# A change to a kernel

A Trainium2 kernel in Tile for eight cores. Each change is traced through the code before it is run; then its result is given, and at the end why.

## The inputs

From the reference program:

~~~python
kernel_name = 'mk_cond_seq_d2_seqx_r4_787b85'
~~~

The reference program's inputs, by name, type and shape, before any split over the cores:

~~~text
x: bfloat16 [2, 1024, 288]
cond_1152: bfloat16 [2, 288]
L0_cond_W_qkv: bfloat16 [288, 864]
L0_cond_b_qkv: bfloat16 [864]
L0_cond_W_proj: bfloat16 [288, 288]
L0_cond_b_proj: bfloat16 [288]
L0_cond_W_fc1: bfloat16 [288, 1152]
L0_cond_b_fc1: bfloat16 [1152]
L0_cond_W_fc2: bfloat16 [1152, 288]
L0_cond_b_fc2: bfloat16 [288]
L0_cond_W_ada: bfloat16 [288, 1728]
L0_cond_b_ada: bfloat16 [1728]
L1_cond_w_adaln: bfloat16 [288, 1728]
L1_cond_b_adaln: bfloat16 [1728]
L1_cond_w_qkv: bfloat16 [288, 864]
L1_cond_b_qkv: bfloat16 [864]
L1_cond_w_proj: bfloat16 [288, 288]
L1_cond_b_proj: bfloat16 [288]
L1_cond_w_gate: bfloat16 [288, 4]
L1_cond_w1: bfloat16 [4, 288, 1152]
L1_cond_b1: bfloat16 [4, 1152]
L1_cond_w2: bfloat16 [4, 1152, 288]
L1_cond_b2: bfloat16 [4, 288]
~~~

## The kernel

This version passes the check below.

~~~python
import concourse.bass as bass
import concourse.tile as tile
from concourse import mybir
from concourse.libnrt import PhysicalAddress, logical_to_physical_core_id
from concourse.masks import make_identity
F32 = mybir.dt.float32
F16 = mybir.dt.float16
BF16 = mybir.dt.bfloat16
ACTF = mybir.ActivationFunctionType
OP = mybir.AluOpType
AX = mybir.AxisListType
PSUM = bass.MemoryType.PSUM
SHIFT = 30.0
QS = 18 ** -0.5
KV_V = 512
KV_W = 512 + 304
GELU = ACTF.Gelu_apprx_tanh
LOOK = 2
def input_shard_spec():
    return {"x": ("core_a", ("core_b", "hbm"), None), "cond_1152": ("core_a", None)}
def chip_peers(arm):
    node = arm.node_id_4
    base = arm.logical % 128 - arm.logical % 8
    addr = [PhysicalAddress.from_phys(logical_to_physical_core_id(base + r, node, trn_type="TRN2"))
            for r in range(8)]
    return arm.logical % 8, addr
def kk(k):
    return 97 if k == 2 else 96
def kernel(tc, ins, outs):
    nc = tc.nc
    with tc.tile_pool(name="w", bufs=1) as W, tc.tile_pool(name="act", bufs=1) as A, \
            tc.tile_pool(name="tmp", bufs=3) as T, \
            tc.tile_pool(name="ps_s", bufs=2, space=PSUM) as PS, \
            tc.tile_pool(name="ps_o", bufs=1, space=PSUM) as PO, \
            tc.tile_pool(name="ps_m", bufs=2, space=PSUM) as PM:
        with tc.manual_schedule(engines={mybir.EngineType.PE, mybir.EngineType.Activation}):
            Kernel(tc, nc, ins, outs[0], W, A, T, PS, PO, PM).run()
class Kernel:
    def __init__(self, tc, nc, ins, out, W, A, T, PS, PO, PM):
        self.tc, self.nc, self.ins, self.out = tc, nc, ins, out
        self.W, self.A, self.T, self.PS, self.PO, self.PM = W, A, T, PS, PO, PM
        self.gate_dep = None
        self.last_gelu = None
    def mps(self, dt=F32, n=512):
        return self.PM.tile([128, n], dt, name="ps_m", tag="m")
    def order(self, later, earlier, sync=False):
        self.tc.add_manual_dep(
            later.ins, earlier.ins.name,
            mybir.DependencyInfo(mybir.DependencyClass.Sync if sync else mybir.DependencyClass.NoSync,
                                 mybir.DependencyReason.DATA), reason="order")
    def dma(self, eng, out, in_):
        d = eng.dma_start(out=out, in_=in_)
        if self.gate_dep is not None:
            self.order(d, self.gate_dep, sync=True)
        return d
    def load_aug(self, eng, name, w, b, n, tag=None):
        t = self.W.tile([97, 3, n], BF16, name=name, tag=tag or name)
        self.dma(eng, t[0:96, :, :], w.rearrange("(k p) n -> p k n", p=96))
        self.dma(eng, t[96:97, 2, :], b)
        return t
    def load_qkv(self, l, w, b, engs):
        self.dma(engs[0], self.qkv_w[l][0:96], w.rearrange("(k p) n -> p k n", p=96))
        self.dma(engs[1], self.qkv_w[l][96:97, 2, 576:864], b[None, 576:864])
        with self.nc.allow_non_contiguous_dma(reason="16 short runs per bias row"):
            for i in range(2):
                self.dma(engs[1], self.wqk[l][96:97, 2, i, :, :].rearrange("p q (h d) -> p (q h) d", d=32)[:, :, 0:18],
                         b[None, 288 * i:288 * (i + 1)].rearrange("o (h d) -> o h d", d=18))
    def clear_qk(self, l, eng):
        w = self.wqk[l]
        eng.memset(w[:], 0.0)
        for i, v in enumerate((-SHIFT / QS, 1.0)):
            eng.memset(w[96:97, 2, i, :, :].rearrange("p q (h d) -> p (q h) d", d=32)[:, :, 18:19], v)
    def pad_qk(self, l, engs):
        w, src = self.wqk[l], self.qkv_w[l]
        for n, (i, q) in enumerate((i, q) for i in range(2) for q in range(4)):
            engs[n % len(engs)].tensor_copy(
                w[0:96, :, i, q, :].rearrange("p k (h d) -> p k h d", d=32)[:, :, :, 0:18],
                src[0:96, :, i * 288 + q * 72:i * 288 + (q + 1) * 72].rearrange("p k (h d) -> p k h d", d=18))
    def act_set_exp(self):
        p = self.nc.scalar.preload_act_table_set("exp_and_others")
        if self.last_gelu is not None:
            self.order(p, self.last_gelu)
    def ln(self, src, xh):
        nc, T = self.nc, self.T
        st = T.tile([128, 6], F32, name="st", tag="st")
        mv = T.tile([128, 2], F32, name="mv", tag="mv")
        rs = T.tile([128, 1], F32, name="rs", tag="rs")
        nc.vector.bn_stats(st[:], src)
        nc.vector.bn_aggr(mv[:], st[:])
        nc.vector.tensor_scalar(rs[:], mv[:, 1:2], 1e-6, None, OP.add)
        nc.gpsimd.tensor_tensor(rs[:], rs[:], self.mhalf[:], OP.pow)
        nc.vector.tensor_scalar(xh, src, mv[:, 0:1], rs[:], OP.subtract, OP.mult)
    def transpose_mod(self, xh, hT, ss, o, act_help=False):
        nc = self.nc
        ps = self.PM.tile([96, 3, 128], F16, name="ps_t", tag="m")
        for c in range(3):
            nc.tensor.transpose(ps[:, c, :], xh[:, c * 96:(c + 1) * 96], self.ident[:])
        for c in range(3):
            if c == 1 and act_help:
                nc.scalar.activation(hT[0:96, c, :], ps[:, c, :], ACTF.Identity,
                                     bias=ss[:, o + c:o + c + 1], scale=ss[:, o + 3 + c:o + 4 + c])
            else:
                nc.vector.tensor_scalar(hT[0:96, c, :], ps[:, c, :],
                                        ss[:, o + 3 + c:o + 4 + c], ss[:, o + c:o + c + 1], OP.mult, OP.add)
    def warm(self, n):
        ps = self.mps()
        for _ in range(n):
            self.nc.tensor.matmul(ps[:], lhsT=self.zero[:, 0:128], rhs=self.zero[:], start=True, stop=True)
    def new_hT(self, name):
        t = self.A.tile([97, 3, 128], F16, name=name)
        self.nc.vector.memset(t[96:97, 2, :], 1.0)
        return t
    def ada_cols(self, l, o):
        nc = self.nc
        w = self.ada_w[l]
        ss = self.ss[l]
        ps = self.mps()
        for jj in range(2):
            j = jj + o // 2
            for c in range(3):
                for k in range(3):
                    nc.tensor.matmul(ps[0:96, jj * 3 + c:jj * 3 + c + 1],
                                     lhsT=w[0:kk(k), k, j * 288 + c * 96:j * 288 + c * 96 + 96],
                                     rhs=self.sc[0:kk(k), k:k + 1], start=(k == 0), stop=(k == 2))
        nc.vector.tensor_copy(ss[:, o:o + 3], ps[0:96, 0:3])
        nc.vector.tensor_scalar(ss[:, o + 3:o + 6], ps[0:96, 3:6], 1.0, None, OP.add)
    def ada_gate(self, l, j):
        nc = self.nc
        ps = self.mps()
        for k in range(3):
            nc.tensor.matmul(ps[:, 0:288], lhsT=self.scb[0:kk(k), k, :],
                             rhs=self.ada_w[l][0:kk(k), k, j * 288:(j + 1) * 288], start=(k == 0), stop=(k == 2))
        gt = self.W.tile([128, 288], F32, name="g%d_%d" % (l, j), tag="g1" if (l, j) == (1, 5) else "g")
        nc.vector.tensor_copy(gt[:], ps[:, 0:288])
        return gt
    def k_proj(self, l, t, hT, eng=None):
        nc = self.nc
        ps = self.mps()
        for q in range(4):
            for k in range(3):
                nc.tensor.matmul(ps[:, q * 128:(q + 1) * 128], lhsT=self.wqk[l][0:kk(k), k, 1, q, :],
                                 rhs=hT[0:kk(k), k, :], start=(k == 0 and q == 0), stop=(k == 2),
                                 skip_group_check=True)
        if eng is nc.scalar:
            nc.scalar.copy(self.kv[l][t][0][:, 0:512], ps[:])
        else:
            nc.vector.tensor_copy(self.kv[l][t][0][:, 0:512], ps[:])
    def v_proj(self, l, t, hT):
        nc = self.nc
        ps = self.mps()
        for k in range(3):
            nc.tensor.matmul(ps[:, 0:288], lhsT=hT[0:kk(k), k, :], rhs=self.qkv_w[l][0:kk(k), k, 576:864],
                             start=(k == 0), stop=(k == 2))
        nc.vector.tensor_copy(self.kv[l][t][0][:, KV_V:].rearrange("p (h d) -> p h d", d=19)[:, :, 0:18],
                              ps[:, 0:288].rearrange("p (h d) -> p h d", d=18))
    def q_proj(self, l, t, hT, act_help):
        nc = self.nc
        ps = self.mps()
        for q in range(4):
            for k in range(3):
                nc.tensor.matmul(ps[:, q * 128:(q + 1) * 128], lhsT=self.wqk[l][0:kk(k), k, 0, q, :],
                                 rhs=hT[0:kk(k), k, :], start=(k == 0 and q == 0), stop=(k == 2),
                                 skip_group_check=True)
        for j in range(4):
            r = slice(32 * j, 32 * j + 32)
            dst, src = self.qm[t][r, j, :, :], ps[r, :].rearrange("p (q n) -> p q n", n=128)
            if j % 2 and act_help:
                nc.scalar.copy(dst, src)
            else:
                nc.vector.tensor_copy(dst, src)
    def exchange(self, l, ts):
        tc = self.tc
        recv = [self.kv[l][t][j] for j in range(1, 4) for t in ts]
        with tc.collective(replica_groups=[list(range(8))], shared_outs=[t[:] for t in recv], sems=4) as cc:
            passed = cc.remote_sem_update_broadcast(cc.sems[3]).ins
            for arm in tc.SwitchCoreId([mybir.EngineType.Pool], n=512):
                r, addr = chip_peers(arm)
                for j in range(1, 4):
                    pa = addr[r - r % 4 + (r - j) % 4]
                    for t in ts:
                        cc.remote_dma(self.kv[l][t][j][:], self.kv[l][t][0][:], remote_sem=cc.sems[j - 1],
                                      pid=pa.pnc, routing_id=pa.rid, dma_engine_mask=0xffff)
            for j in range(1, 4):
                cc.wait_inc(cc.sems[j - 1], 16 * len(ts), acquire=[self.kv[l][t][j][:] for t in ts])
            cc.wait_inc(cc.sems[3], passed.remote_sem_inc(), acquire=[self.kv[l][ts[-1]][3][:]])
    def S(self, u):
        nc = self.nc
        l, qt, q, keys = self.units[u]
        sp = self.PS.tile([128, 2, 512], F32, name="s_ps", tag="s")
        for i, (j, kt) in enumerate(keys):
            nc.tensor.matmul(sp[:, i, :], lhsT=self.kv[l][kt][j][:, q * 128:(q + 1) * 128],
                             rhs=self.qm[qt][:, :, q, :], start=True, stop=True)
        pt = self.T.tile([128, 2, 512], BF16, name="pt", tag="pt", bufs=3)
        nc.scalar.activation(pt[:], sp[:], ACTF.Exp, scale=QS)
        self.pts[u] = pt
    def PV(self, u):
        nc = self.nc
        l, qt, q, keys = self.units[u]
        pt = self.pts.pop(u)
        n = self.seen.get((l, qt), 0)
        if n == 0:
            self.o_ps[l, qt] = self.PO.tile([128, 512], F32, name="o_ps%d" % qt, tag="o%d" % qt)
        o = self.o_ps[l, qt]
        last = None
        for jh in range(4):
            h = 4 * q + jh
            for i, (j, kt) in enumerate(keys):
                last = nc.tensor.matmul(
                    o[:, h * 19:(h + 1) * 19], lhsT=pt[:, i, jh * 128:(jh + 1) * 128],
                    rhs=self.kv[l][kt][j][:, KV_V + h * 19:KV_V + (h + 1) * 19],
                    start=(n == 0 and jh == 0 and i == 0), stop=(n >= 12 and i == 1), skip_group_check=True)
        self.seen[l, qt] = n + 1
        return last
    def attn_out(self, l, t, xres, xo, wp):
        nc = self.nc
        ov = self.o_ps[l, t][:, 0:304].rearrange("p (h d) -> p h d", d=19)
        rec = self.T.tile([128, 16], F32, name="rec", tag="rec")
        osb = self.T.tile([128, 288], F16, name="osb", tag="osb")
        nc.vector.reciprocal(rec[:], ov[:, :, 18])
        nc.vector.tensor_tensor(osb[:].rearrange("p (h d) -> p h d", d=18), ov[:, :, 0:18],
                                rec[:, :, None].to_broadcast([128, 16, 18]), OP.mult)
        yield 1
        oT = self.oT[l][t]
        ps = self.PM.tile([72, 4, 128], F16, name="ps_t", tag="m")
        for c in range(4):
            nc.tensor.transpose(ps[:, c, :], osb[:, c * 72:(c + 1) * 72], self.ident[:])
        nc.vector.tensor_copy(oT[0:72, :, :], ps[:])
        yield 1
        ps = self.mps()
        for c in range(4):
            n = 73 if c == 3 else 72
            nc.tensor.matmul(ps[:, 0:288], lhsT=oT[0:n, c, :], rhs=wp()[0:n, c, :], start=(c == 0), stop=(c == 3))
        nc.vector.tensor_tensor(xo[:], ps[:, 0:288], xres, OP.add)
    def norm_T(self, src, hT, ss, o, fast):
        xh = self.T.tile([128, 288], F16, name="xh", tag="xh")
        self.ln(src, xh[:])
        if fast:
            self.warm(2)
        yield 1 if fast else 3
        self.transpose_mod(xh[:], hT, ss, o, fast)
        yield 1
    def fc1_group(self, ps, w1, chunks, hT):
        nc = self.nc
        for i, c in enumerate(chunks):
            for k in range(3):
                nc.tensor.matmul(ps[:, i * 128:(i + 1) * 128], lhsT=w1[0:kk(k), k, c * 128:(c + 1) * 128],
                                 rhs=hT[0:kk(k), k, :], start=(k == 0 and i % 4 == 0), stop=(k == 2),
                                 skip_group_check=True)
    def fc2(self, w2, b2, hm, ps):
        nc = self.nc
        nc.tensor.matmul(ps[:, 0:288], lhsT=self.ones[:], rhs=b2[:], start=True, stop=False)
        for c in range(9):
            nc.tensor.matmul(ps[:, 0:288], lhsT=hm[:, c, :], rhs=w2[:, c, :], start=False, stop=(c == 8))
    def chain0(self, t):
        nc, A, T = self.nc, self.A, self.T
        x2 = A.tile([128, 288], F32, name="x2_%d" % t)
        yield from self.attn_out(0, t, self.xt[:, t, :], x2, lambda: self.G["wp0"])
        h2T = self.new_hT("h2T0_%d" % t)
        yield from self.norm_T(x2[:], h2T, self.ss[0], 6, t == 1)
        hm = T.tile([128, 9, 128], F16, name="hm", tag="hm", bufs=1)
        if t == 0:
            for g in range(3):
                ps = self.mps()
                self.fc1_group(ps, self.fc1, range(3 * g, 3 * g + 3), h2T)
                nc.vector.tensor_copy(hm[:, 3 * g:3 * g + 3, :], ps[:, 0:384].rearrange("p (c n) -> p c n", n=128))
                yield 1
            self.last_gelu = nc.scalar.activation(hm[:], hm[:], GELU)
        else:
            for g in range(3):
                ps = self.mps()
                self.fc1_group(ps, self.fc1, range(3 * g, 3 * g + 3), h2T)
                self.last_gelu = nc.scalar.activation(hm[:, 3 * g:3 * g + 3, :],
                                                      ps[:, 0:384].rearrange("p (c n) -> p c n", n=128), GELU)
        self.act_set_exp()
        yield 1
        ps = self.mps()
        self.fc2(self.w2g, self.b2g, hm, ps)
        x3 = A.tile([128, 288], F32, name="x3_%d" % t)
        nc.vector.tensor_tensor(x3[:], ps[:, 0:288], x2[:], OP.add)
        self.x3[t] = x3
        hT = self.new_hT("hT1_%d" % t)
        yield from self.norm_T(x3[:], hT, self.ss[1], 0, t == 1)
        self.k_proj(1, t, hT, nc.scalar if t == 1 else nc.vector)
        yield 1
        self.v_proj(1, t, hT)
        self.exchange(1, [t])
        yield 1
        self.q_proj(1, t, hT, True)
        yield 1
    def gating(self, hT):
        nc, T = self.nc, self.T
        lg = T.tile([128, 4], F32, name="lg", tag="lg")
        ps = self.mps()
        for k in range(3):
            nc.tensor.matmul(ps[:, 0:4], lhsT=hT[0:96, k, :], rhs=self.L1["gate"][:, k, :],
                             start=(k == 0), stop=(k == 2))
        nc.vector.tensor_copy(lg[:], ps[:, 0:4])
        cnt = T.tile([128, 4], F32, name="cnt", tag="cnt")
        cmp = T.tile([128, 4, 4], F32, name="cmp", tag="cmp")
        for j in range(4):
            lj = lg[:, j:j + 1]
            if j > 0:
                nc.vector.tensor_tensor(cmp[:, j, 0:j], lj.to_broadcast([128, j]), lg[:, 0:j], OP.is_gt)
            nc.vector.tensor_tensor(cmp[:, j, j:4], lj.to_broadcast([128, 4 - j]), lg[:, j:4], OP.is_ge)
        nc.vector.tensor_reduce(cnt[:], cmp[:].rearrange("p j e -> p e j"), AX.X, OP.add)
        sel = T.tile([128, 4], F32, name="sel", tag="sel")
        nc.vector.tensor_scalar(sel[:], cnt[:], 2.5, None, OP.is_lt)
        sl = T.tile([128, 4], F32, name="sl", tag="sl")
        nc.vector.tensor_tensor(sl[:], sel[:], lg[:], OP.mult)
        sm = T.tile([128, 1], F32, name="sm", tag="sm")
        nc.vector.tensor_reduce(sm[:], sl[:], AX.X, OP.add)
        d = T.tile([128, 4], F32, name="d", tag="d")
        nc.vector.tensor_scalar(d[:], lg[:], 2.0, sm[:], OP.mult, OP.subtract)
        nc.scalar.activation(d[:], d[:], ACTF.Tanh, scale=0.5)
        nc.vector.tensor_scalar(d[:], d[:], 0.5, 0.5, OP.mult, OP.add)
        cw = T.tile([128, 4], F32, name="cw", tag="cw")
        nc.vector.tensor_tensor(cw[:], d[:], sel[:], OP.mult)
        return cw
    def chain1(self, t, tail):
        nc, A, T, L1 = self.nc, self.A, self.T, self.L1
        x4 = A.tile([128, 288], F32, name="x4_%d" % t)
        yield from self.attn_out(1, t, self.x3[t][:], x4, lambda: self.G["wp1"])
        h2T = self.new_hT("h2T1_%d" % t)
        yield from self.norm_T(x4[:], h2T, self.ss[1], 6, tail)
        hm = T.tile([128, 36, 128], F16, name="hmall", tag="hmall", bufs=1)
        acc = A.tile([128, 288], F32, name="acc%d" % t)
        cw = None
        def out_expert(e):
            ps = self.mps()
            self.fc2(L1["w2"][e], L1["b2"][e], hm[:, 9 * e:9 * e + 9, :], ps)
            if e == 0:
                nc.vector.tensor_scalar(acc[:], ps[:, 0:288], cw[:, 0:1], None, OP.mult)
            else:
                nc.vector.scalar_tensor_tensor(acc[:], ps[:, 0:288], cw[:, e:e + 1], acc[:], OP.mult, OP.add)
        def group(ps, g, n):
            for i in range(n):
                c = g * n + i
                if c < 36:
                    self.fc1_group(ps[:, i * 128:(i + 1) * 128], L1["w1"][c // 9], [c % 9], h2T) if False else None
            flat = [g * n + i for i in range(n) if g * n + i < 36]
            for i, c in enumerate(flat):
                for k in range(3):
                    nc.tensor.matmul(ps[:, i * 128:(i + 1) * 128],
                                     lhsT=L1["w1"][c // 9][0:kk(k), k, (c % 9) * 128:(c % 9 + 1) * 128],
                                     rhs=h2T[0:kk(k), k, :], start=(k == 0 and i % 4 == 0), stop=(k == 2),
                                     skip_group_check=True)
            return flat
        if tail:
            done = 0
            for g in range(5):
                ps = self.PS.tile([128, 1024], F32, name="s_ps", tag="s")
                flat = group(ps, g, 8)
                self.last_gelu = nc.scalar.activation(
                    hm[:, flat[0]:flat[-1] + 1, :],
                    ps[:, 0:128 * len(flat)].rearrange("p (c n) -> p c n", n=128), GELU)
                if g == 0:
                    cw = self.gating(h2T)
                if g >= 2:
                    out_expert(g - 2)
                yield 1
            out_expert(3)
        else:
            cw = self.gating(h2T)
            hp = hm
            for g in range(9):
                ps = self.mps()
                flat = group(ps, g, 4)
                nc.vector.tensor_copy(hp[:, 4 * g:4 * g + 4, :], ps[:].rearrange("p (c n) -> p c n", n=128))
                yield 1
            for e in range(4):
                self.last_gelu = nc.scalar.activation(hm[:, 9 * e:9 * e + 9, :], hp[:, 9 * e:9 * e + 9, :], GELU)
            self.act_set_exp()
            yield 1
            for e in range(4):
                out_expert(e)
                yield 1
        fin = A.tile([128, 288], BF16, name="fin%d" % t)
        nc.vector.tensor_tensor(acc[:], acc[:], self.G["g1"][:], OP.mult)
        nc.vector.tensor_tensor(fin[:], acc[:], x4[:], OP.add)
        fall = A.tile([128, 8, 288], BF16, name="fall%d" % t)
        with self.tc.collective(replica_groups=[list(range(8))], shared_outs=[fall[:]], sems=1) as cc:
            inc = cc.remote_dma_broadcast_einops(fall[:], fin[:], remote_sem=cc.sems[0], repeat="R p f -> S p R f")
            cc.wait_inc(cc.sems[0], inc, acquire=[fall[:]])
        of = self.out.rearrange("b (r t p) c -> p (b r) t c", t=2, p=128)
        nc.sync.dma_start(out=of[:, :, t, :], in_=fall[:])
        yield 1
    def b2_rows(self, name):
        t = self.W.tile([128, 288], BF16, name=name)
        self.nc.gpsimd.memset(t[:], 0.0)
        return t
    def run(self):
        tc, nc, ins, W, A, T = self.tc, self.nc, self.ins, self.W, self.A, self.T
        p0, p1 = "L0_cond_", "L1_cond_"
        c_col = W.tile([96, 3], BF16, name="c_col")
        xt = self.xt = A.tile([128, 2, 288], BF16, name="xt")
        ada0 = W.tile([97, 3, 1728], BF16, name="ada0")
        self.ada_w = [ada0]
        self.qkv_w = [W.tile([97, 3, 864], BF16, name="qkv%d" % l) for l in range(2)]
        self.wqk = [W.tile([97, 3, 2, 4, 128], BF16, name="wqk%d" % l) for l in range(2)]
        self.ss = [W.tile([96, 12], F32, name="ss%d" % l) for l in range(2)]
        self.zero = W.tile([128, 512], F16, name="zero")
        self.mhalf = W.tile([128, 1], F32, name="mhalf")
        self.sc = W.tile([97, 3], F16, name="sc")
        self.qm = [A.tile([128, 4, 4, 128], F16, name="qm%d" % t) for t in range(2)]
        self.ident = W.tile([128, 128], F16, name="ident")
        ident_f = W.tile([128, 128], F32, name="ident_f")
        wa = ins[p0 + "W_ada"].rearrange("(k p) n -> p k n", p=96)
        nc.sync.dma_start(out=xt[:], in_=ins["x"][0].rearrange("(t p) c -> p t c", p=128))
        with nc.allow_non_contiguous_dma(reason="tiny"):
            nc.scalar.dma_start(out=c_col[:], in_=ins["cond_1152"][0].rearrange("(k p) -> p k", p=96))
        nc.sync.dma_start(out=ada0[0:96, :, 0:576], in_=wa[:, :, 0:576])
        nc.scalar.dma_start(out=ada0[96:97, 2, :], in_=ins[p0 + "b_ada"][None, :])
        self.act_set_exp()
        nc.vector.memset(self.zero[:], 0.0)
        nc.vector.memset(self.mhalf[:], -0.5)
        nc.vector.memset(self.sc[:], 1.0)
        make_identity(nc, ident_f[:])
        hT = [self.new_hT("hT0_%d" % t) for t in range(2)]
        self.clear_qk(0, nc.vector)
        self.load_qkv(0, ins[p0 + "W_qkv"], ins[p0 + "b_qkv"], [nc.sync, nc.sync])
        nc.sync.dma_start(out=ada0[0:96, :, 576:1728], in_=wa[:, :, 576:1728])
        nc.vector.tensor_copy(self.ident[:], ident_f[:])
        self.warm(8)
        xh = [T.tile([128, 288], F16, name="xh", tag="xh") for t in range(2)]
        self.ln(xt[:, 0, :], xh[0][:])
        ex = W.tile([96, 3], F32, name="ex")
        nc.scalar.activation(ex[:], c_col[:], ACTF.Exp, scale=-1.0)
        nc.vector.tensor_scalar(ex[:], ex[:], 1.0, None, OP.add)
        nc.vector.reciprocal(ex[:], ex[:])
        nc.vector.tensor_tensor(self.sc[0:96, :], ex[:], c_col[:], OP.mult)
        self.ln(xt[:, 1, :], xh[1][:])
        for t in range(2):
            nc.gpsimd.memset(self.qm[t][:], 0.0)
        self.ada_cols(0, 0)
        self.pad_qk(0, [nc.vector])
        for t in range(2):
            self.transpose_mod(xh[t][:], hT[t], self.ss[0], 0, True)
        self.scb = W.tile([97, 3, 128], F16, name="scb")
        nc.gpsimd.tensor_copy(self.scb[:], self.sc[:, :, None].to_broadcast([97, 3, 128]))
        self.kv = [[[A.tile([128, KV_W], F16, name="kv%d_%d_%d" % (l, t, j)) for j in range(4)]
                    for t in range(2)] for l in range(2)]
        for l in range(2):
            for t in range(2):
                nc.gpsimd.memset(self.kv[l][t][0][:, KV_V:], 1.0)
        self.oT = [[A.tile([73, 4, 128], F16, name="oT%d_%d" % (l, t)) for t in range(2)] for l in range(2)]
        for l in range(2):
            for t in range(2):
                nc.gpsimd.memset(self.oT[l][t][:], 1.0)
        self.ones = W.tile([128, 128], F16, name="ones")
        nc.gpsimd.memset(self.ones[:], 1.0)
        def load_proj(eng, l, w, b):
            t = W.tile([73, 4, 288], BF16, name="proj%d" % l, tag="proj")
            nc.gpsimd.memset(t[:], 0.0)
            self.dma(eng, t[0:72], w.rearrange("(k p) n -> p k n", p=72))
            self.dma(eng, t[72:73, 3, :], b)
            return t
        proj = [load_proj(nc.sync, 0, ins[p0 + "W_proj"], ins[p0 + "b_proj"][None, :])]
        self.fc1 = self.load_aug(nc.sync, "fc1", ins[p0 + "W_fc1"], ins[p0 + "b_fc1"][None, :], 1152)
        fc2 = W.tile([128, 9, 288], BF16, name="fc2")
        self.dma(nc.sync, fc2[:], ins[p0 + "W_fc2"].rearrange("(k p) n -> p k n", p=128))
        b2_0 = self.b2_rows("b2_0")
        self.dma(nc.sync, b2_0[0:1, :], ins[p0 + "b_fc2"][None, :])
        L1 = self.L1 = {}
        G = self.G = {}
        self.x3 = [None, None]
        self.w2g = W.tile([128, 9, 288], F16, name="w2g")
        self.b2g = W.tile([128, 288], F16, name="b2g")
        def fold_gate(l, g):
            wp = W.tile([73, 4, 288], F16, name="wp%d" % l)
            for c in range(4):
                nc.gpsimd.tensor_tensor(wp[:, c, :], proj[l][:, c, :], g[0:73, :], OP.mult)
            return wp
        def hook_load(last):
            self.gate_dep = last
            w = W.tile([97, 3, 1728], BF16, name="ada1")
            self.dma(nc.sync, w[0:96], ins[p1 + "w_adaln"].rearrange("(k p) n -> p k n", p=96))
            self.dma(nc.sync, w[96:97, 2, :], ins[p1 + "b_adaln"][None, :])
            self.ada_w.append(w)
            self.clear_qk(1, nc.gpsimd)
            self.load_qkv(1, ins[p1 + "w_qkv"], ins[p1 + "b_qkv"], [nc.sync, nc.sync])
            proj.append(load_proj(nc.sync, 1, ins[p1 + "w_proj"], ins[p1 + "b_proj"][None, :]))
            L1["gate"] = W.tile([96, 3, 4], BF16, name="wgate")
            self.dma(nc.sync, L1["gate"][:], ins[p1 + "w_gate"].rearrange("(k p) n -> p k n", p=96))
            L1["w1"], L1["w2"], L1["b2"] = [], [], []
            for e in range(4):
                L1["w1"].append(self.load_aug(nc.sync, "w1_%d" % e, ins[p1 + "w1"][e], ins[p1 + "b1"][e:e + 1], 1152))
                t = W.tile([128, 9, 288], BF16, name="w2_%d" % e)
                self.dma(nc.sync, t[:], ins[p1 + "w2"][e].rearrange("(k p) n -> p k n", p=128))
                L1["w2"].append(t)
                b2 = self.b2_rows("b2_1_%d" % e)
                self.dma(nc.sync, b2[0:1, :], ins[p1 + "b2"][e:e + 1])
                L1["b2"].append(b2)
        def gate_msa0(last):
            G["wp0"] = fold_gate(0, self.ada_gate(0, 2))
        def gate_mlp0(last):
            g = self.ada_gate(0, 5)
            nc.gpsimd.tensor_tensor(self.b2g[:], b2_0[:], g[:], OP.mult)
            for c in range(9):
                nc.gpsimd.tensor_tensor(self.w2g[:, c, :], fc2[:, c, :], g[:], OP.mult)
        def pad1(last):
            self.pad_qk(1, [nc.gpsimd])
        def gate_msa1(last):
            G["wp1"] = fold_gate(1, self.ada_gate(1, 2))
        def gate_mlp1(last):
            G["g1"] = self.ada_gate(1, 5)
        U = self.units = []
        quads = range(4)
        own0 = [(0, 0), (0, 1)]
        U += [(0, 0, q, own0) for q in quads] + [(0, 1, q, own0) for q in quads]
        for qt in range(2):
            U += [(0, qt, q, [(j, 0), (j, 1)]) for j in range(1, 4) for q in quads]
        A0, A1 = [(0, 0), (1, 0)], [(2, 0), (3, 0)]
        B0, B1 = [(0, 1), (1, 1)], [(2, 1), (3, 1)]
        U += [(1, 0, q, ks) for ks in (A0, A1) for q in quads]
        U += [(1, 1, q, A0) for q in quads]
        U += [(1, 0, q, ks) for ks in (B0, B1) for q in quads]
        U += [(1, 1, q, ks) for ks in (A1, B0, B1) for q in quads]
        self.pts, self.seen, self.o_ps = {}, {}, {}
        N = len(U)
        hooks = {1: hook_load, 5: lambda last: self.ada_cols(0, 6), 7: gate_msa0, 9: gate_mlp0, 14: pad1,
                 15: lambda last: self.ada_cols(1, 0), 17: lambda last: self.ada_cols(1, 6), 33: gate_msa1,
                 41: gate_mlp1}
        c00, c01 = self.chain0(0), self.chain0(1)
        c10, c11 = self.chain1(0, False), self.chain1(1, True)
        plan = [[c00, 19, 1], [c01, 31, 2], [c10, 51, 2]]
        need = {32: c00, 40: c01}
        self.k_proj(0, 0, hT[0])
        self.q_proj(0, 0, hT[0], True)
        self.k_proj(0, 1, hT[1], nc.scalar)
        self.S(0)
        self.S(1)
        self.v_proj(0, 0, hT[0])
        self.v_proj(0, 1, hT[1])
        self.exchange(0, [0, 1])
        self.q_proj(0, 1, hT[1], False)
        ahead = 2
        for u in range(N):
            while ahead < min(N, u + 3):
                if ahead in need:
                    if u < ahead - 1:
                        break
                    for _ in need[ahead]:
                        pass
                self.S(ahead)
                ahead += 1
            last = self.PV(u)
            if u in hooks:
                hooks[u](last)
            for st in plan:
                if u >= st[1]:
                    for _ in range(st[2]):
                        st[1] = u
                        d = next(st[0], None)
                        if d is None:
                            st[1] = N
                            break
                        if d > 1:
                            st[1] = u + d
                            break
        for c in (c10, c11):
            for _ in c:
                pass
~~~

## The check

Each version is built for the chip and then run in the instruction-level simulator with its race detector on. The run must end, and the outputs must be finite and agree with the reference within bounds. A version can fail by a data race, a semaphore race, a deadlock, NaN or inf, wrong values, a read of memory that it has not written, or a refusal by the build. The simulator fills memory that was never written with NaN and refuses most reads of bytes that still belong to an earlier tile. Tile gives a tile its slot at its first write; tiles of one tag take their slots in the order in which the code first writes them, while other ready work may be reordered; a deadlock over slots is found when the kernel is built. The race detector takes semaphore waits and drains, with what follows from them, as order. Queue order serves between TensorE's matmuls and transposes, except in the row-tile case below; on another engine it does not order a compute instruction's write after an earlier compute instruction's read, whatever the distance. It also counts as data races, when nothing orders them, two engines on one PSUM bank and 32-partition quadrant, reads included; two matmuls from different row tiles of one tiling mode into one bank and quadrant; and two Pool instructions in which different Q7 cores both read or both write the same 16 partitions, the cores being counted from each operand's start partition. A wait on an engine's compute instruction covers its earlier compute instructions. Most reads of SBUF or PSUM bytes last written under another tensor's name are refused, padding included.

## Change 1, to the kernel above

~~~diff
--- before.py
+++ after.py
@@ -33,7 +33,8 @@
             tc.tile_pool(name="ps_s", bufs=2, space=PSUM) as PS, \
             tc.tile_pool(name="ps_o", bufs=1, space=PSUM) as PO, \
             tc.tile_pool(name="ps_m", bufs=2, space=PSUM) as PM:
-        with tc.manual_schedule(engines={mybir.EngineType.PE, mybir.EngineType.Activation}):
+        with tc.manual_schedule(engines={mybir.EngineType.PE, mybir.EngineType.Activation, mybir.EngineType.DVE,
+                                        mybir.EngineType.Pool}):
             Kernel(tc, nc, ins, outs[0], W, A, T, PS, PO, PM).run()
 class Kernel:
     def __init__(self, tc, nc, ins, out, W, A, T, PS, PO, PM):
@@ -80,7 +81,7 @@
         p = self.nc.scalar.preload_act_table_set("exp_and_others")
         if self.last_gelu is not None:
             self.order(p, self.last_gelu)
-    def ln(self, src, xh):
+    def ln_stats(self, src):
         nc, T = self.nc, self.T
         st = T.tile([128, 6], F32, name="st", tag="st")
         mv = T.tile([128, 2], F32, name="mv", tag="mv")
@@ -89,12 +90,16 @@
         nc.vector.bn_aggr(mv[:], st[:])
         nc.vector.tensor_scalar(rs[:], mv[:, 1:2], 1e-6, None, OP.add)
         nc.gpsimd.tensor_tensor(rs[:], rs[:], self.mhalf[:], OP.pow)
-        nc.vector.tensor_scalar(xh, src, mv[:, 0:1], rs[:], OP.subtract, OP.mult)
-    def transpose_mod(self, xh, hT, ss, o, act_help=False):
-        nc = self.nc
+        return mv, rs
+    def ln_apply(self, src, xh, mr):
+        self.nc.vector.tensor_scalar(xh, src, mr[0][:, 0:1], mr[1][:], OP.subtract, OP.mult)
+    def transposes(self, xh):
         ps = self.PM.tile([96, 3, 128], F16, name="ps_t", tag="m")
         for c in range(3):
-            nc.tensor.transpose(ps[:, c, :], xh[:, c * 96:(c + 1) * 96], self.ident[:])
+            self.nc.tensor.transpose(ps[:, c, :], xh[:, c * 96:(c + 1) * 96], self.ident[:])
+        return ps
+    def modulate(self, ps, hT, ss, o, act_help):
+        nc = self.nc
         for c in range(3):
             if c == 1 and act_help:
                 nc.scalar.activation(hT[0:96, c, :], ps[:, c, :], ACTF.Identity,
@@ -130,7 +135,7 @@
         for k in range(3):
             nc.tensor.matmul(ps[:, 0:288], lhsT=self.scb[0:kk(k), k, :],
                              rhs=self.ada_w[l][0:kk(k), k, j * 288:(j + 1) * 288], start=(k == 0), stop=(k == 2))
-        gt = self.W.tile([128, 288], F32, name="g%d_%d" % (l, j), tag="g1" if (l, j) == (1, 5) else "g")
+        gt = self.W.tile([128, 288], F32, name="g%d_%d" % (l, j), tag="g%d%d" % (l, j))
         nc.vector.tensor_copy(gt[:], ps[:, 0:288])
         return gt
     def k_proj(self, l, t, hT, eng=None):
@@ -233,11 +238,12 @@
         nc.vector.tensor_tensor(xo[:], ps[:, 0:288], xres, OP.add)
     def norm_T(self, src, hT, ss, o, fast):
         xh = self.T.tile([128, 288], F16, name="xh", tag="xh")
-        self.ln(src, xh[:])
+        mr = self.ln_stats(src)
+        self.ln_apply(src, xh[:], mr)
         if fast:
             self.warm(2)
         yield 1 if fast else 3
-        self.transpose_mod(xh[:], hT, ss, o, fast)
+        self.modulate(self.transposes(xh[:]), hT, ss, o, fast)
         yield 1
     def fc1_group(self, ps, w1, chunks, hT):
         nc = self.nc
@@ -393,7 +399,7 @@
         p0, p1 = "L0_cond_", "L1_cond_"
         c_col = W.tile([96, 3], BF16, name="c_col")
         xt = self.xt = A.tile([128, 2, 288], BF16, name="xt")
-        ada0 = W.tile([97, 3, 1728], BF16, name="ada0")
+        ada0 = W.tile([97, 3, 1728], BF16, name="ada0", tag="ada")
         self.ada_w = [ada0]
         self.qkv_w = [W.tile([97, 3, 864], BF16, name="qkv%d" % l) for l in range(2)]
         self.wqk = [W.tile([97, 3, 2, 4, 128], BF16, name="wqk%d" % l) for l in range(2)]
@@ -403,7 +409,6 @@
         self.sc = W.tile([97, 3], F16, name="sc")
         self.qm = [A.tile([128, 4, 4, 128], F16, name="qm%d" % t) for t in range(2)]
         self.ident = W.tile([128, 128], F16, name="ident")
-        ident_f = W.tile([128, 128], F32, name="ident_f")
         wa = ins[p0 + "W_ada"].rearrange("(k p) n -> p k n", p=96)
         nc.sync.dma_start(out=xt[:], in_=ins["x"][0].rearrange("(t p) c -> p t c", p=128))
         with nc.allow_non_contiguous_dma(reason="tiny"):
@@ -414,27 +419,29 @@
         nc.vector.memset(self.zero[:], 0.0)
         nc.vector.memset(self.mhalf[:], -0.5)
         nc.vector.memset(self.sc[:], 1.0)
-        make_identity(nc, ident_f[:])
+        make_identity(nc, self.ident[:])
         hT = [self.new_hT("hT0_%d" % t) for t in range(2)]
         self.clear_qk(0, nc.vector)
         self.load_qkv(0, ins[p0 + "W_qkv"], ins[p0 + "b_qkv"], [nc.sync, nc.sync])
         nc.sync.dma_start(out=ada0[0:96, :, 576:1728], in_=wa[:, :, 576:1728])
-        nc.vector.tensor_copy(self.ident[:], ident_f[:])
-        self.warm(8)
+        self.warm(9)
+        nc.gpsimd.memset(self.qm[0][:], 0.0)
         xh = [T.tile([128, 288], F16, name="xh", tag="xh") for t in range(2)]
-        self.ln(xt[:, 0, :], xh[0][:])
         ex = W.tile([96, 3], F32, name="ex")
         nc.scalar.activation(ex[:], c_col[:], ACTF.Exp, scale=-1.0)
+        mr0 = self.ln_stats(xt[:, 0, :])
         nc.vector.tensor_scalar(ex[:], ex[:], 1.0, None, OP.add)
         nc.vector.reciprocal(ex[:], ex[:])
         nc.vector.tensor_tensor(self.sc[0:96, :], ex[:], c_col[:], OP.mult)
-        self.ln(xt[:, 1, :], xh[1][:])
+        mr1 = self.ln_stats(xt[:, 1, :])
+        self.ln_apply(xt[:, 0, :], xh[0][:], mr0)
+        self.ln_apply(xt[:, 1, :], xh[1][:], mr1)
+        nc.gpsimd.memset(self.qm[1][:], 0.0)
+        self.pad_qk(0, [nc.vector])
+        self.ada_cols(0, 0)
+        pt0 = [self.transposes(xh[t][:]) for t in range(2)]
         for t in range(2):
-            nc.gpsimd.memset(self.qm[t][:], 0.0)
-        self.ada_cols(0, 0)
-        self.pad_qk(0, [nc.vector])
-        for t in range(2):
-            self.transpose_mod(xh[t][:], hT[t], self.ss[0], 0, True)
+            self.modulate(pt0[t], hT[t], self.ss[0], 0, True)
         self.scb = W.tile([97, 3, 128], F16, name="scb")
         nc.gpsimd.tensor_copy(self.scb[:], self.sc[:, :, None].to_broadcast([97, 3, 128]))
         self.kv = [[[A.tile([128, KV_W], F16, name="kv%d_%d_%d" % (l, t, j)) for j in range(4)]
@@ -443,13 +450,9 @@
             for t in range(2):
                 nc.gpsimd.memset(self.kv[l][t][0][:, KV_V:], 1.0)
         self.oT = [[A.tile([73, 4, 128], F16, name="oT%d_%d" % (l, t)) for t in range(2)] for l in range(2)]
-        for l in range(2):
-            for t in range(2):
-                nc.gpsimd.memset(self.oT[l][t][:], 1.0)
         self.ones = W.tile([128, 128], F16, name="ones")
-        nc.gpsimd.memset(self.ones[:], 1.0)
         def load_proj(eng, l, w, b):
-            t = W.tile([73, 4, 288], BF16, name="proj%d" % l, tag="proj")
+            t = W.tile([73, 4, 288], BF16, name="proj%d" % l)
             nc.gpsimd.memset(t[:], 0.0)
             self.dma(eng, t[0:72], w.rearrange("(k p) n -> p k n", p=72))
             self.dma(eng, t[72:73, 3, :], b)
@@ -472,7 +475,7 @@
             return wp
         def hook_load(last):
             self.gate_dep = last
-            w = W.tile([97, 3, 1728], BF16, name="ada1")
+            w = W.tile([97, 3, 1728], BF16, name="ada1", tag="ada")
             self.dma(nc.sync, w[0:96], ins[p1 + "w_adaln"].rearrange("(k p) n -> p k n", p=96))
             self.dma(nc.sync, w[96:97, 2, :], ins[p1 + "b_adaln"][None, :])
             self.ada_w.append(w)
@@ -517,7 +520,7 @@
         U += [(1, 1, q, ks) for ks in (A1, B0, B1) for q in quads]
         self.pts, self.seen, self.o_ps = {}, {}, {}
         N = len(U)
-        hooks = {1: hook_load, 5: lambda last: self.ada_cols(0, 6), 7: gate_msa0, 9: gate_mlp0, 14: pad1,
+        hooks = {1: lambda last: self.ada_cols(0, 6), 2: gate_msa0, 3: gate_mlp0, 4: hook_load, 14: pad1,
                  15: lambda last: self.ada_cols(1, 0), 17: lambda last: self.ada_cols(1, 6), 33: gate_msa1,
                  41: gate_mlp1}
         c00, c01 = self.chain0(0), self.chain0(1)
@@ -533,6 +536,10 @@
         self.v_proj(0, 1, hT[1])
         self.exchange(0, [0, 1])
         self.q_proj(0, 1, hT[1], False)
+        for l in range(2):
+            for t in range(2):
+                nc.gpsimd.memset(self.oT[l][t][:], 1.0)
+        nc.gpsimd.memset(self.ones[:], 1.0)
         ahead = 2
         for u in range(N):
             while ahead < min(N, u + 3):
~~~

### Trace

1. The hunks in order.
 - `manual_schedule` gains DVE and Pool.
 - `ln` splits into `ln_stats` (tags st, mv, rs) and `ln_apply`.
 - `transpose_mod` splits into `transposes` (PM tag "m", two slots) and `modulate`.
 - Gate tiles get their own tags, g02, g05, g12 and g15.
 - `norm_T` uses the split helpers.
 - `ada0` takes tag "ada".
 - `ident_f` is dropped and `make_identity` writes the F16 `ident`.
 - `warm` goes from 8 to 9, and the prologue is reordered with `qm` memsets between the statistics.
 - The `oT` and `ones` memsets leave their place; the two `proj` tiles stop sharing a slot.
 - `ada1` takes tag "ada".
 - Hooks become 1 `ada_cols(0,6)`, 2 `gate_msa0`, 3 `gate_mlp0`, 4 `hook_load`.
 - The `oT` and `ones` memsets reappear after the last prologue `q_proj`.

2. Fixed order on four engines. Can it close a cycle? PE, Activation, DVE and Pool now all follow the text. If every wait points to an earlier line, the text itself is a valid serial order. Only a slot whose older tile is still used on a later line can break that. The tags therefore have to be walked.

3. Tag "m", two slots, in the prologue. `warm(9)` takes the first, `ada_cols(0, 0)` the second. `pt0[0]` takes the first once the warm matmuls end. `pt0[1]` takes the second once both DVE reads of the ada columns end. Those reads, `nc.vector.tensor_copy(ss[:, o:o + 3], ps[0:96, 0:3])` and the add after it, stand before the transposes in the text. Two tiles are live and two slots exist. `k_proj(0, 0, ...)` then waits for `modulate(pt0[0], ...)`, which is also earlier. Inside the generators each "m" tile is filled and drained between two yields, so interleaved chains never hold one across a step.

4. Tags of the T pool, three slots. In the prologue `mr0` and `mr1` are both live, two of three; `xh` likewise. In `norm_T` `mv` and `rs` are consumed by `ln_apply` before any yield. `xh` lives across one yield, and at most two chains overlap. `pt` has three slots: `S(2)` is emitted before `PV(0)`, so units 0, 1 and 2 are live. At u=30, `ahead` is 32, which is in `need`, and 30 < 31 breaks; at u=31 `c00` is drained first and `S(32)`, `S(33)` follow, with at most units 31 to 33 live. That fits.

5. Tag "hm", one slot. `c00` is exhausted at u=31 before `S(32)`, and `c01` starts at u=31 in the plan loop, after that. The last read of the first `hm`, in `fc2`, therefore precedes the first write of the second. "hmall": `c11` runs only after `c10` in the final loop. Tags o0 and o1: units 8 to 19 finish query tile 0, and `attn_out` runs right after PV(19); layer 1 opens o0 at unit 32. The o1 tile of layer 0 finishes at unit 31; its next opening is PV(40), and `need[40]` drains `c01` before S(40).

6. Tag "ada", one slot, the riskiest sharing. Who reads `ada0` last? Reads are `ada_cols(0, 0)` in the prologue, `ada_cols(0, 6)` at u=1, `ada_gate(0, 2)` at u=2, `ada_gate(0, 5)` at u=3. `hook_load` at u=4 makes the first write of `ada1`, on the SP queue. Its readers come at 15, 17, 33 and 41 through `self.ada_w[1]`, appended at 4. No read of `ada_w[0]` follows u=3, so the release is earlier than the acquire. Under the old hook order the load at 1 would have preceded reads at 5, 7 and 9; the hook hunk moves it behind them. Could the SP queue stall something needed for that release? The rest of `ada0` and the L0 loads are traced before, and the release needs PE matmuls whose inputs are `sc`, `scb` and `ada0`. It needs nothing behind `ada1`.

7. Bytes of `ada1` read. Rows 0:96 are wholly loaded; row 96 is loaded at k=2 only. `kk(k)` gives 97 only for k=2, so no leftover of `ada0` is read.

8. Moved memsets. `oT` and `ones` are written before the unit loop. The first `oT` use is `chain0` from u=19: `tensor_copy(oT[0:72, :, :], ps[:])` on DVE, then matmuls reading row 72 at c=3. `ones` is first read in `fc2`. `qm[0]` and `qm[1]` are cleared before `q_proj(0, 0, ...)`. `scb` is written before `ada_gate`. Each write precedes its read in the text, and Tile derives the waits.

9. Pool as an in-order queue. `pow` of each `ln_stats` now sits behind folds and exchanges. At u=2 `fold_gate` waits for the `proj0` load, which has no `gate_dep`, because that is set at u=4. At u=3 `gate_mlp0` waits for `fc2` and `b2_0`, ungated too. At u=14 `pad_qk(1, [nc.gpsimd])` waits for the gated load, which waits for PV(4) on PE. Does PV(4) wait for Pool work after it? No: it needs `pt`, own keys and o1 only. Exchanges run in the same order on all cores, with sends before the waits; if those waits sit on Pool, everything feeding the peers' sends is earlier there as well. The internals of `collective` are not printed.

10. Pool core ownership. The Trainium skill warns that consecutive Pool instructions do not order different Q7 cores. The `qm`, `oT` and `ones` memsets and the identity all start at partition 0, so one core keeps the same partitions. `clear_qk(1, ...)` writes partition 96 from an operand starting at 96 after a full memset; that overlap on `w` is one Tile tracks, and its text is unchanged.

11. `make_identity` into F16. It used to write F32. The values 0 and 1 are exact in F16, and the target is SBUF. The body of the helper is not printed; the printed lines show nothing illegal. `transposes` reads an F16 `ident` with F16 `xh` into F16 PSUM, as the widths require.

12. Arithmetic. `mr0` and `mr1` pair with tiles 0 and 1 in `ln_apply`. `sc[0:96]` is finished before `ada_cols` and `scb`. `ss[0]` columns 0:6 are written before `modulate`, and 6:12 at u=1, ahead of `c00`. `wp0` and `w2g` are set by u=3. The ninth warm matmul writes a tile that nothing reads.

13. Space. `ada` sharing returns 10368 bytes per partition and `ident_f` 512; two more gate slots cost 2304 and the second `proj` 2304. The total falls.

14. Weighing. No cycle, unwritten read or unordered pair was found. The riskiest access is the first write of `ada1` into the slot of `ada0`; it is closed by `3: gate_mlp0, 4: hook_load`. What remains is the unprinted behaviour of `make_identity` and of the collectives under a fixed Pool order. The forecast is a pass.

Verdict before the run: it passes the check (chance of passing: 80 in 100).

### Result

The version passed the check.

## Why change 1 passed

A near version deadlocked:

~~~text
concourse.bass_interp.DeadlockException: Deadlock detected!
Tile proj1_3477 (needed by I-3478, InstMemset from kernel.py::456) is waiting for a slot of tag 'proj' of pool 'w' (bufs=1); all of that tag's slots are held by proj0_258.
Tile g0_5_3656 (needed by I-3657, InstTensorCopy from kernel.py::139) is waiting for a slot of tag 'g' of pool 'w' (bufs=1); all of that tag's slots are held by g0_2_3619.
Tile ps_m_3801 (needed by I-3802, InstMatmult from kernel.py::127) is waiting for a slot of tag 'm' of pool 'ps_m' (bufs=2); all of that tag's slots are held by ps_m_3652, ps_m_3754.
[cut]
~~~

From that version to this one:

~~~diff
--- before.py
+++ after.py
@@ -136,5 +136,5 @@
             nc.tensor.matmul(ps[:, 0:288], lhsT=self.scb[0:kk(k), k, :],
                              rhs=self.ada_w[l][0:kk(k), k, j * 288:(j + 1) * 288], start=(k == 0), stop=(k == 2))
-        gt = self.W.tile([128, 288], F32, name="g%d_%d" % (l, j), tag="g1" if (l, j) == (1, 5) else "g")
+        gt = self.W.tile([128, 288], F32, name="g%d_%d" % (l, j), tag="g%d%d" % (l, j))
         nc.vector.tensor_copy(gt[:], ps[:, 0:288])
         return gt
@@ -400,5 +400,5 @@
         c_col = W.tile([96, 3], BF16, name="c_col")
         xt = self.xt = A.tile([128, 2, 288], BF16, name="xt")
-        ada0 = W.tile([97, 3, 1728], BF16, name="ada0")
+        ada0 = W.tile([97, 3, 1728], BF16, name="ada0", tag="ada")
         self.ada_w = [ada0]
         self.qkv_w = [W.tile([97, 3, 864], BF16, name="qkv%d" % l) for l in range(2)]
@@ -453,5 +453,5 @@
         self.ones = W.tile([128, 128], F16, name="ones")
         def load_proj(eng, l, w, b):
-            t = W.tile([73, 4, 288], BF16, name="proj%d" % l, tag="proj")
+            t = W.tile([73, 4, 288], BF16, name="proj%d" % l)
             nc.gpsimd.memset(t[:], 0.0)
             self.dma(eng, t[0:72], w.rearrange("(k p) n -> p k n", p=72))
@@ -476,5 +476,5 @@
         def hook_load(last):
             self.gate_dep = last
-            w = W.tile([97, 3, 1728], BF16, name="ada1")
+            w = W.tile([97, 3, 1728], BF16, name="ada1", tag="ada")
             self.dma(nc.sync, w[0:96], ins[p1 + "w_adaln"].rearrange("(k p) n -> p k n", p=96))
             self.dma(nc.sync, w[96:97, 2, :], ins[p1 + "b_adaln"][None, :])
@@ -521,5 +521,5 @@
         self.pts, self.seen, self.o_ps = {}, {}, {}
         N = len(U)
-        hooks = {1: hook_load, 5: lambda last: self.ada_cols(0, 6), 7: gate_msa0, 9: gate_mlp0, 14: pad1,
+        hooks = {1: lambda last: self.ada_cols(0, 6), 2: gate_msa0, 3: gate_mlp0, 4: hook_load, 14: pad1,
                  15: lambda last: self.ada_cols(1, 0), 17: lambda last: self.ada_cols(1, 6), 33: gate_msa1,
                  41: gate_mlp1}
~~~

With Pool and DVE added to `manual_schedule`, both run in the order of the text, so a slot must never wait for a release that stands later on the same queue. That rule follows from the code and the message.

The near version broke it. Its `hook_load` at u=1 made `nc.gpsimd.memset(t[:], 0.0)` claim proj1 in the one slot of tag 'proj'. The slot's release needs `fold_gate`'s reads of `proj[l]`, Pool work of `7: gate_msa0`, behind that memset. The message names I-3478, an InstMemset, waiting on proj0_258. The stalled fold also keeps g0_2_3619, so the DVE copy I-3657 waits; ps_m_3652 is likely the PSUM tile that this copy should drain.

Here `name="proj%d" % l` without the shared tag gives proj1 its own slot. The gates have separate tags, and `2: gate_msa0, 3: gate_mlp0, 4: hook_load` puts the layer-0 folds ahead of the load. The same order protects the new shared "ada" slot: the last read of `ada0`, at u=3, precedes the first write of `ada1` at u=4.

The original kernel had the 'proj' tag and old hooks too. Pool and DVE stood outside `manual_schedule` there, so the folds could likely be scheduled ahead of the memset. Each of these edits alone was not run.

The trace in hindsight. The forecast was right. Step 2 set the deciding test, that only a slot "whose older tile is still used on a later line" can break a textual order, and step 6 applied it to "ada". The proj pair, where the near version stuck first in the message, was only listed in step 1 and counted in step 13; the gate tags were likewise not walked. Two details are false, and neither touches the verdict. Step 1 puts the `qm` memsets "between the statistics", but `qm[0]` is cleared before the first `ln_stats` and `qm[1]` after both `ln_apply` calls. Step 9 puts the `pow` of "each" `ln_stats` behind folds and exchanges, but the two of the prologue stand ahead of them all. Step 10's "one Tile tracks", step 11 on `make_identity` and step 9 on the collectives rested on unprinted code. The pass settles that none of these stops the simulator's check; it settles nothing about the chip.

To carry over. When an engine is put under a fixed order, check for each single-slot tag that every read of the old tile, on whichever engine, stands in the text before the first write of the new one.
